# A change to a kernel

A Trainium2 kernel in raw Bass. Each change is traced through the code before it is run; then its result is given, and at the end why.

## The inputs

From the reference program:

~~~python
kernel_name = 'mk_vit_tower_cls_d1_tok_img1024_r4_6f9102'
~~~

The reference program's inputs, by name, type and shape:

~~~text
x: float32 [16, 3, 256, 256]
cls_tok: float32 [1, 1, 256]
L0_tok_scharr: float32 [2, 1, 3, 3]
L0_attn_WQ: float32 [256, 256]
L0_attn_WK: float32 [256, 256]
L0_attn_WV: float32 [256, 256]
L0_ffn_norm_gamma: float32 [256]
L0_ffn_slot_norm_gamma: float32 [256]
L0_ffn_slot_embeds: float32 [8, 128, 256]
L0_ffn_w1: float32 [8, 256, 1024]
L0_ffn_b1: float32 [8, 1024]
L0_ffn_w2: float32 [8, 1024, 256]
L0_ffn_b2: float32 [8, 256]
~~~

## The kernel

This version passes the check below. Parts that the changes do not touch are left out, as marked.

~~~python
import concourse.bass as bass
from concourse import mybir
from contextlib import ExitStack
def vit_tower(
    nc: bass.Bass,
    x: bass.AP,
    cls_tok: bass.AP,
    scharr: bass.AP,
    wq: bass.AP,
    wk: bass.AP,
    wv: bass.AP,
    norm_gamma: bass.AP,
# ... lines 13 to 19 left out
):
# ... lines 21 to 29 left out
    R = x.shape[2] // P
# ... lines 31 to 35 left out
    G = 4
    NG = B // G
    J = DH // P
    IT = 2 * G
# ... lines 40 to 51 left out
    with ctx:
# ... lines 53 to 151 left out
        w1_lo, w1_hi, hT_hi, hT_lo, w2_hi, w2_lo, eo_f, xrow, gray = phase(
            ("w1_lo", [P, J // 2, C, 2 * P], f32r), ("w1_hi", [P, J // 2, C, 2 * P], f32r),
            ("hT_hi", [P, RING, W], f32r), ("hT_lo", [P, RING, W], f32r),
            ("w2_hi", [P, 2, 2, D], f32r), ("w2_lo", [P, 2, 2, D], f32r), ("eo_f", [P, 2 * W], f32),
            ("xrow", [P, CH, R * D], f32), ("gray", [P, R + 2, XW], f32))
        _, cT_hi0, cT_hi1, cT_lo1, oT, _, cT_lo0 = phase(
            ("next_x", [P, 2, R * D + 2 * C * NT], f32),
            ("cT_hi0", [P, E, NT], f32r), ("cT_hi1", [P, E, NT], f32r), ("cT_lo1", [P, E, NT], f32r),
            ("oT", [P, 2, C, NT], f32), ("gap", [P, 952], f32), ("cT_lo0", [P, E, NT], f32r))
# ... lines 161 to 164 left out
        acc_bank = [bank(k).rearrange("p (r w) -> p r w", r=R) for k in (6, 7)]
# ... lines 166 to 185 left out
        conv_done = sem("conv_done")
# ... lines 187 to 222 left out
        y_split = sem("y_split")
# ... lines 224 to 229 left out
        cexp_ready = sem("cexp_ready")
        lT_ready = sem("lT_ready")
# ... lines 232 to 259 left out
        ccls_copied = sem("ccls_copied")
# ... lines 261 to 272 left out
        def apart(eng):
            eng.sem_inc(passed, 1)
# ... lines 275 to 279 left out
        def _(sp):
# ... lines 281 to 296 left out
            def load_image(t, i):
                sp.wait_ge(gray_done, t)
                apart(sp)
# ... lines 300 to 307 left out
            def load_w1(g, e, q, w=None):
                n, k = (g * E + e) * (J // 2) + q, q % 2
                sp.wait_ge(w1_split, n + 1)
                apart(sp)
                sp.dma_start(w1_in[:, k, :, :], w1[e if w is None else w].rearrange("(c p) h -> p c h", p=P)
                             [:, :, 2 * q * P:(2 * q + 2) * P]).then_inc(w1_loaded[k], 16)
            def load_w2(g, e, q):
                n, k = (g * E + e) * (J // 2) + q, q % 2
                sp.wait_ge(w2_split, n + 1)
                apart(sp)
                sp.dma_start(w2_in[:, k, :, :], w2[e].rearrange("(j p) d -> p j d", p=P)
                             [:, 2 * q:2 * q + 2, :]).then_inc(w2_loaded[k], 16)
            def load_b2(g, e):
                sp.wait_ge(eo_summed, g * E + e + 1)
                apart(sp)
# ... lines 323 to 329 left out
            def group(g, last):
                def experts(pair, final):
                    t = g * G + 2 + pair
                    for odd in range(2):
                        e = pair * 2 + odd
                        for q in range(J // 2):
                            if q < J // 2 - 2:
                                load_w1(g, e, q + 2)
                            elif not (final and odd):
                                load_w1(g, e + 1, q + 2 - J // 2)
                            elif not last:
                                load_w1(g, E, q + 2 - J // 2, 0)
                            load_w2(g, e, q)
                            if not last and not odd and q == 1:
                                sp.wait_ge(slots_split, (g + 1) * IT * C)
                                apart(sp)
                                load_image(t, t + G - 2)
                            if not last and odd and q == 0:
                                load_halo(t)
                        load_b2(g, e)
                with sp.Fori(0, E // 2 - 1) as pair:
                    experts(pair, False)
# ... lines 352 to 357 left out
                apart(sp)
# ... lines 359 to 365 left out
        def _(pool):
# ... lines 367 to 382 left out
            def group(g, last):
# ... lines 384 to 392 left out
                for b in range(G):
                    n = g * G + b
                    pool.wait_ge(clsv_ready, n + 1)
                    apart(pool)
# ... lines 397 to 412 left out
        def _(pe):
            def mm3(o, w_hi, w_lo, x_hi, x_lo, first, last, shared=False):
                nc.tensor.matmul(o, w_lo, x_hi, start=first, stop=False, skip_group_check=shared)
                nc.tensor.matmul(o, w_hi, x_lo, start=False, stop=False, skip_group_check=shared)
                return nc.tensor.matmul(o, w_hi, x_hi, start=False, stop=last, skip_group_check=shared)
            def transpose(o, i):
                return nc.tensor.transpose(o, i, ident[0:i.shape[0], 0:i.shape[0]])
            def conv(s, k, r):
# ... lines 421 to 426 left out
                for dy in range(3):
                    shift, row = divmod(r + dy - 1, R)
                    for dx in range(3):
                        m = nc.tensor.matmul(acc_bank[k][:, r, :],
# ... lines 431 to 582 left out
            def disp_lT(g, i):
                pe.wait_ge(lsb_ready, (g * IT + i) * R + R)
                for a in range(HE):
# ... lines 586 to 591 left out
                    if a % 2:
                        m.then_inc(lT_ready, 1)
# ... lines 594 to 608 left out
            def disp_slots(g, i):
                b, k = i // 2, i % 2
                pe.wait_ge(y_split, g * G + b + 1)
# ... lines 612 to 685 left out
            def group(g, last):
# ... lines 687 to 749 left out
                if not last:
# ... lines 751 to 759 left out
        def _(act):
# ... lines 761 to 765 left out
            def edge_abs(t, b, acc):
                act.wait_ge(conv_done, t + 1)
# ... lines 768 to 772 left out
            def pe_edge_abs(s):
                act.wait_ge(pe_conv_done, s + 1)
                nc.scalar.activation(edge[:, 2 * s, :, :], acc_bank[0], ACT.Abs)
                nc.scalar.activation(acc_bank[1], acc_bank[1], ACT.Abs).then_inc(pe_abs_done, 1)
# ... lines 777 to 879 left out
            def disp_lsb(g, i):
                b = i // 2
                if b >= 2:
                    act.wait_ge(lT_ready, (g * IT + i - 3) * 2)
                    act.wait_ge(cexp_ready, (g * G + b - 1) * R)
# ... lines 885 to 889 left out
            def disp_cexp(g, b, rs=range(R)):
                n = g * G + b
                for r in rs:
                    act.wait_ge(cneg_ready, n * R + r + 1)
                    nc.scalar.activation(cexp[:, b, r, :], lsb[:, b % 2, r, :], ACT.Exp,
                                         bias=cneg[:, r:r + 1],
                                         accum_out=csum[:, b * R + r:b * R + r + 1]).then_inc(cexp_ready, 1)
# ... lines 897 to 921 left out
            def disp_slots(g, i):
                for c in range(C):
                    act.wait_ge(slots_ready, (g * IT + i) * C + c + 1)
                    copy(slot_view(slot_hi, i, c), bank(6 + c).rearrange("p (e m) -> p e m", m=P),
                         scale=gam[:, c:c + 1]).then_inc(slots_rounded, 1)
            def gelu(g, e, j):
                t = (g * E + e) * J + j
                k = j % RING
                act.wait_ge(hidden_ready, t + 1)
                nc.scalar.activation(bank(k), bank(k), ACT.Gelu, bias=b1T[:, bass.ds(e * J + j, 1)])\
                  .then_inc(gelu_done, 1)
                act.wait_ge(gelu_done, t + 1)
                act.wait_ge(tile_free, t + 1)
                copy(hT_hi[:, k, :], bank(k)).then_inc(hT_rounded, 1)
            def round_w1(g, e, q):
                n, k = (g * E + e) * 2 + q // 2, q % 2
                act.wait_ge(w1_loaded[k], 16 * n + 16)
                copy(w1_hi[:, q, :, :], w1_in[:, k, :, :]).then_inc(w1_rounded, 1)
            def expert_hi(g, e):
                act.wait_ge(eo_summed, g * E + e + 2)
                copy(slot_hi[:, e, :], eo_f[:, :]).then_inc(eo_rounded, 1)
            def comb_cT(g, b):
                n = g * G + b
                for k in range(E // 2):
                    act.wait_ge(cT_ready, n * E // 2 + k + 1)
                    if b >= 2:
                        act.wait_ge(outT_ready, (n - 1) * C)
                    copy(cT_hi[b % 2][:, 2 * k:2 * k + 2, 0:NQ],
                         bank(k).rearrange("p (e n) -> p e n", e=2)).then_inc(cT_rounded, 1)
            def comb_oT(g, b):
                n = g * G + b
                for c in range(C):
                    act.wait_ge(outT_ready, n * C + c + 1)
                    if b >= 2:
                        act.wait_ge(fin_ready, n - 1)
                    copy(ocls[:, c, b:b + 1], bank(4 + c)[:, NQ:NQ + 1])
                    copy(oT[:, b % 2, c, :], bank(4 + c)[:, 0:NT]).then_inc(outT_copied, 1)
            def root1(g):
                act.wait_ge(ve1_ready, g + 1)
                nc.scalar.activation(sd1[:, :], ve1[:, :], ACT.Sqrt).then_inc(sd1_ready, 1)
            root1(0)
            attn_front(0, 0)
            attn_front(0, 1)
            def group(g, last):
                attn_g(g, 0)
                attn_v(g, 0)
                for b in range(G):
                    if b >= 1:
                        attn_pT(g, b - 1)
                        attn_cls(g, b - 1)
                    if b < G - 1:
                        attn_g(g, b + 1)
                    if b == G - 1:
                        disp_sqrt(g, 0)
                    attn_exp(g, b)
                    if b < G - 1:
                        attn_v(g, b + 1)
                    if b < G - 2:
                        attn_front(g, b + 2)
                disp_yT(g, 0)
                attn_pT(g, G - 1)
                attn_cls(g, G - 1)
                disp_lsb(g, 0)
                disp_lsb(g, 1)
                disp_yT(g, 1)
                disp_exp(g, 0)
                disp_y(g, 0)
                disp_lsb(g, 2)
                disp_d(g, 0)
                disp_exp(g, 1)
                disp_cexp(g, 0)
                for i in range(IT):
                    if i == IT - 1:
                        gelu(g, 0, 0)
                    disp_slots(g, i)
                    if i % 2 and i + 3 < IT:
                        disp_yT(g, (i + 3) // 2)
                    if i + 1 < IT:
                        disp_d(g, i + 1)
                    if i == 0:
# ... lines 1002 to 1011 stand in the diff
                        disp_y(g, i // 2 + 1)
                    if i == 2 or i == 4:
# ... lines 1014 to 1025 stand in the diff
                        round_w1(g, e, 3)
                    if j in (3, 5, 7) and not final:
                        round_w1(g, e + 1, j // 2 - 1)
                def experts(pair, final):
                    for odd in range(2):
                        e = pair * 2 + odd
                        for j in range(2, J + 2):
                            if j < J:
                                tile(e, j, final and odd)
                            elif not (final and odd):
                                tile(e + 1, j - J, False)
                            if j == 2 and not odd and not last:
# ... lines 1038 to 1044 stand in the diff
                        expert_hi(g, e)
                tile(0, 1, False)
                with act.Fori(0, E // 2 - 1) as pair:
                    experts(pair, False)
                experts(E // 2 - 1, True)
                for b in range(G):
                    if b < G - 1:
                        comb_cT(g, b + 1)
                    if b == 0 and not last:
                        root1(g + 1)
                    comb_oT(g, b)
                if not last:
                    attn_front(g + 1, 0)
                    attn_front(g + 1, 1)
            over_groups(act, group)
        @block.vector
        def _(dve):
            STT = nc.vector.scalar_tensor_tensor
            f = lambda t: t.bitcast(f32)
            def lo(o, value, hi):
                return nc.vector.tensor_tensor(o, value, f(hi), ALU.subtract)
            class Link:
                def __init__(self, s, base):
                    self.s, self.base, self.n = s, base, 0
                def mark(self, ins):
                    self.n += 1
                    ins.then_inc(self.s, 1)
                def wait(self):
                    dve.wait_ge(self.s, self.base + self.n)
                def __call__(self, ins):
                    self.mark(ins)
                    self.wait()
            T_LINKS = 13
            def gray_sum(o, first, px, link):
                link(STT(first, px[:, 1, :].rearrange("p (r w) -> p r w", r=R), GRAY_W[1], first,
                         ALU.mult, ALU.add))
                return STT(o, px[:, 2, :].rearrange("p (r w) -> p r w", r=R), GRAY_W[2], first,
                           ALU.mult, ALU.add)
            def gray_rest(t, acc, link):
                dve.wait_ge(gray_first, t + 1)
                gray_sum(gray[:, 1:R + 1, 1:D + 1], acc[0], xrow, link).then_inc(gray_done, 1)
            def pe_gray_rest(s, link):
                dve.wait_ge(pe_gray_first, s + 1)
                gray_sum(gray_p[:, s, :, 1:D + 1], first_p[:, s, :].rearrange("p (r w) -> p r w", r=R),
                         x_p, link).then_inc(pe_gray_done, 1)
            def conv_tap(t, tap, accs, link):
                dy, dx = divmod(tap, 3)
                if tap == 0:
                    dve.wait_ge(halo_loaded, 64 * t + 64)
                    dve.wait_ge(gray_done, t + 1)
                src = gray[:, dy:dy + R, dx:dx + D]
                for k, acc in enumerate(accs):
                    w = taps[:, 9 * k + tap:9 * k + tap + 1]
                    if tap == 0:
                        m = nc.vector.tensor_scalar(acc, src, w, None, ALU.mult)
                    else:
                        m = STT(acc, src, w, acc, ALU.mult, ALU.add)
                if tap == 8:
                    m.then_inc(conv_done, 1)
                else:
                    link(m)
            def edge_sum(t, b, acc, link):
                dve.wait_ge(abs_done, t + 1)
                e = edge[:, b, :, :]
                link(nc.vector.tensor_tensor(e, acc[1], e, ALU.add))
            def pe_edge_sum(s, link):
                dve.wait_ge(pe_abs_done, s + 1)
                e = edge[:, 2 * s, :, :]
                nc.vector.tensor_tensor(e, acc_bank[1], e, ALU.add).then_inc(pe_edge_summed, 1)
                dve.wait_ge(pe_edge_summed, s + 1)
            def edge_stats(b, link):
                for r in range(R):
                    link(nc.vector.bn_stats(st1[:, r, :], edge[:, b, r, :]))
                apart(dve)
                for r in range(R):
                    m = nc.vector.bn_aggr(mv1_b[:, r, :], st1[:, r, :])
                link(m)
                nc.vector.tensor_copy(mv1[:, bass.ds(b * R, R), :], mv1_b[:, :, :]).then_inc(edge_done, 1)
            link = Link(disp_link, 0)
            tokens = Link(token_link, 0)
# ... lines 1125 to 1158 left out
            for tap in range(0, 2):
                conv_tap(0, tap, acc_sbuf[0], tokens)
# ... lines 1161 to 1169 left out
            for tap in range(2, 4):
                conv_tap(0, tap, acc_sbuf[0], tokens)
# ... lines 1172 to 1175 left out
            for tap in range(4, 6):
                conv_tap(0, tap, acc_sbuf[0], tokens)
# ... lines 1178 to 1182 left out
            edge_stats(0, tokens)
# ... lines 1184 to 1192 left out
            for tap in range(6, 9):
                conv_tap(0, tap, acc_sbuf[0], tokens)
# ... lines 1195 to 1208 left out
            for tap in range(0, 7):
                conv_tap(1, tap, acc_sbuf[1], tokens)
# ... lines 1211 to 1222 left out
            edge_sum(0, 1, acc_sbuf[0], tokens)
            edge_stats(1, tokens)
            for tap in range(7, 9):
                conv_tap(1, tap, acc_sbuf[1], tokens)
            pe_edge_sum(1, tokens)
            edge_stats(2, tokens)
            edge_sum(1, 3, acc_sbuf[1], tokens)
            edge_stats(3, tokens)
# ... lines 1231 to 1276 left out
            def attn_res(g, b, link):
# ... lines 1278 to 1290 left out
                apart(dve)
# ... lines 1292 to 1308 left out
            def disp_y(g, b):
                n, k = g * G + b, b % 2
                if b >= 2:
                    dve.wait_ge(yT_ready, n - 1)
                    dve.wait_ge(y_split, n - 1)
# ... lines 1314 to 1320 left out
            def disp_split_y(g, b):
                n, k = g * G + b, b % 2
                dve.wait_ge(y_rounded, n + 1)
                lo(y_lo[:, k, :, :], y[:, k, :, :], y_hi[:, k, :, :]).then_inc(y_split, 1)
# ... lines 1325 to 1328 left out
            def disp_max(g, b, link, rs=range(R)):
                n = g * G + b
                for r in rs:
                    dve.wait_ge(lsb_ready, (g * IT + 2 * b + 1) * R + r + 1)
                    if b >= 1:
                        dve.wait_ge(cexp_ready, n * R)
# ... lines 1335 to 1337 left out
            def disp_maxT(g, i, link):
                for q in range(2):
                    e0 = i % 2 * HE + 2 * q
                    dve.wait_ge(lT_ready, (g * IT + i) * 2 + q + 1)
# ... lines 1342 to 1429 left out
            def group(g, last):
# ... lines 1431 to 1436 left out
                        attn_rinv(g, b - 1, link)
                        attn_pT(g, b - 1)
                    attn_mask(g, b, link)
                    if b < G - 1:
                        attn_g(g, b + 1)
                    else:
                        disp_norm(g, 0, link)
                        disp_y(g, 0)
                        disp_yT(g, 0)
                    if b >= 1:
                        attn_res(g, b - 1, link)
                    if b == G - 2:
                        disp_vars(g, 0)
                    if b < G - 1:
                        attn_v(g, b + 1)
                    if b < G - 2:
                        attn_front(g, b + 2)
                    if b < G - 3:
                        attn_xhat(g, b + 3, link)
                attn_rinv(g, G - 1, link)
                attn_pT(g, G - 1)
                disp_y(g, 1)
                attn_res(g, G - 1, link)
                disp_vars(g, 1)
                assert link.n == A_LINKS
                link = Link(disp_link, SETUP_LINKS + g * L_LINKS)
                disp_maxT(g, 0, link)
                disp_yT(g, 1)
                disp_scale(g, 0, link)
                disp_split_y(g, 0)
                disp_maxT(g, 1, link)
                disp_d(g, 0)
                disp_max(g, 0, link)
                disp_scale(g, 1, link)
                for i in range(IT):
                    if i == 2:
                        disp_y(g, 3)
                    if i % 2 and i // 2 + 1 < G:
                        disp_split_y(g, i // 2 + 1)
                    if i % 2 and i + 3 < IT:
                        disp_yT(g, (i + 3) // 2)
                    if i == IT - 3:
                        disp_slots(g, i)
                        disp_d(g, i + 1)
                        disp_maxT(g, i + 2, link)
                    elif i + 2 < IT:
                        disp_maxT(g, i + 2, link)
                        disp_d(g, i + 1)
                    if i == IT - 1:
                        dve.wait_ge(slots_ready, (g + 1) * IT * C)
                        round_w2(g, 0, 0)
                        split_hidden(g, 0, 0)
                    if i != IT - 3:
                        disp_slots(g, i)
                    if i == 0:
                        disp_norm(g, 1, link)
                        disp_y(g, 2)
                    if i == IT - 2:
                        disp_d(g, i + 1)
                    if i + 2 < IT:
                        disp_scale(g, i + 2, link)
                    if i + 1 < IT and i > 0:
                        disp_max(g, (i + 1) // 2, link, [1 - i % 2])
                assert link.n == L_LINKS
                def experts(pair, final):
                    t = g * G + 2 + pair
                    link = Link(token_link, TOKEN_LINKS + (t - 2) * T_LINKS)
                    for odd in range(2):
                        e = pair * 2 + odd
                        for j in range(2, J + 2):
                            if j < J:
                                split_hidden(g, e, j)
                            elif not (final and odd):
                                split_hidden(g, e + 1, j - J)
                            if j in (3, 5):
                                round_w2(g, e, j // 2 + 1)
                            if j == 7 and not (final and odd):
                                round_w2(g, e + 1, 0)
                            step = odd * J + j - 2
                            if last:
# ... lines 1517 to 1537 stand in the diff
                if not last:
                    nc.vector.memset(gray[:, :, :], 0.0).then_inc(halo_zero, 1)
                with dve.Fori(0, E // 2 - 1) as pair:
                    experts(pair, False)
                experts(E // 2 - 1, True)
                comb_cls(1)
                nc.vector.reciprocal(crinv[:, :], csum[:, :]).then_inc(crinv_ready, 1)
                dve.wait_ge(crinv_ready, g + 1)
                for b in range(G):
                    if b < G - 1:
                        comb_cT(g, b + 1)
                    if b == 0 and not last:
                        first_tokens(g + 1, None)
                    if b >= 1:
                        comb_fin(g, b - 1)
                if not last:
                    attn_front(g + 1, 0)
                    attn_front(g + 1, 1)
                comb_fin(g, G - 1)
                dve.wait_ge(fcls_ready, g + 1)
                dve.wait_ge(cls_stored, 16 * g + 1)
                STT(fcls[:, :], ps[0:G, 512 * 7:512 * 7 + D], rcls[0:G, :], hcls_b[0:G, :], ALU.mult, ALU.add)\
                    .then_inc(fcls_done, 1)
            over_groups(dve, group)
_INS = ['x', 'cls_tok', 'L0_tok_scharr', 'L0_attn_WQ', 'L0_attn_WK', 'L0_attn_WV', 'L0_ffn_norm_gamma',
        'L0_ffn_slot_norm_gamma', 'L0_ffn_slot_embeds', 'L0_ffn_w1', 'L0_ffn_b1', 'L0_ffn_w2', 'L0_ffn_b2']
_OUTS = [((16, 257, 256), 'float32')]
def kernel(**inputs):
    import numpy as _np
    import concourse.bacc as _bacc
    from concourse import mybir as _mybir
    from concourse.bass_utils import run_bass_kernel_spmd as _run
    nc = _bacc.Bacc("TRN2", target_bir_lowering=False, num_devices=1)
    arrays, args = {}, []
    for name in _INS:
        a = _np.ascontiguousarray(inputs[name])
        arrays[f"in_{name}_dram"] = a
        args.append(nc.dram_tensor(f"in_{name}_dram", a.shape, _mybir.dt.from_np(a.dtype), kind="ExternalInput").ap())
    for i, (shape, dtype) in enumerate(_OUTS):
        dt = _mybir.dt.from_np(_np.dtype(dtype))
        args.append(nc.dram_tensor(f"out_{i}_dram", shape, dt, kind="ExternalOutput").ap())
    vit_tower(nc, *args)
    r = _run(nc, [arrays], core_ids=[0])
    got = tuple(r.results[0][f"out_{i}_dram"] for i in range(len(_OUTS)))
    return got[0]
~~~

## The check

Each version is built for the chip and then run in the instruction-level simulator with its race detector on. The run must end, and the outputs must be finite and agree with the reference within bounds. A version can fail by a data race, a semaphore race, a deadlock, NaN or inf, wrong values, a read of memory that it has not written, or a refusal by the build. The simulator fills memory that was never written with NaN and refuses most reads of bytes that still belong to an earlier tile.

## Change 1, to the kernel above

~~~diff
--- before.py
+++ after.py
@@ -1002,10 +1002,17 @@
                         disp_sqrt(g, 1)
                     if i == IT - 2:
                         round_w1(g, 0, 2)
+                    if i == IT - 3:
+                        disp_cexp(g, G - 2, [1])
+                        act.wait_ge(y_split, (g + 1) * G)
+                        act.wait_ge(lT_ready, (g + 1) * IT * 2)
+                        act.wait_ge(cexp_ready, (g * G + G - 1) * R)
+                        round_w1(g, 0, 0)
+                        round_w1(g, 0, 1)
                     if i + 2 < IT:
                         disp_exp(g, i + 2)
-                    if i == 3 or i == 5:
-                        disp_cexp(g, i // 2, [1])
+                    if i == 3:
+                        disp_cexp(g, 1, [1])
                     if i + 3 < IT:
                         disp_lsb(g, i + 3)
                     if i % 2 == 0 and i // 2 + 1 < G:
@@ -1014,12 +1021,6 @@
                         disp_cexp(g, i // 2, [0])
                     if i == IT - 2:
                         disp_cexp(g, G - 1)
-                    if i == IT - 3:
-                        act.wait_ge(y_split, (g + 1) * G)
-                        act.wait_ge(lT_ready, (g + 1) * IT * 2)
-                        act.wait_ge(cexp_ready, (g * G + G - 1) * R)
-                        round_w1(g, 0, 0)
-                        round_w1(g, 0, 1)
                 def tile(e, j, final):
                     gelu(g, e, j)
                     if j == 1:
@@ -1038,7 +1039,7 @@
                                 act.wait_ge(edge_done, g * G + G + pair)
                                 act.wait_ge(halo_zero, 4 + g)
                                 gray_start(g * G + 2 + pair, acc_bank)
-                            if j == 7 and odd and not last:
+                            if j == 8 and odd and not last:
                                 edge_abs(g * G + 2 + pair, pair, acc_bank)
                         if final and odd:
                             comb_cT(g, 0)
@@ -1517,21 +1518,26 @@
                                 continue
                             if step == 1:
                                 gray_rest(t, acc_bank, link)
-                            if 4 <= step < 13 and step != 7:
+                            if step in (4, 5):
                                 conv_tap(t, step - 4, acc_bank, link)
-                            if step == 14:
-                                edge_sum(t, pair, acc_bank, link)
-                            if step == 15:
-                                edge_stats(pair, link)
+                            if 8 <= step < 14:
+                                conv_tap(t, step - 5, acc_bank, link)
                         expert_sum(g, e)
                         if final and odd:
+                            if not last:
+                                dve.wait_ge(conv_done, t + 1)
+                                apart(dve)
                             comb_cls(0)
                             comb_cT(g, 0)
                         else:
                             round_w2(g, e + 1, 1)
                         if not last and not odd:
-                            conv_tap(t, 3, acc_bank, link)
+                            conv_tap(t, 2, acc_bank, link)
                         expert_lo(g, e)
+                        if not last and odd:
+                            edge_sum(t, pair, acc_bank, link)
+                            apart(dve)
+                            edge_stats(pair, link)
                     assert last or link.n == T_LINKS
                 split_hidden(g, 0, 1)
                 round_w2(g, 0, 1)
~~~

### Trace

1. Hunks in order.
 - ACT dispatch loop, `i == IT - 3` (i = 5): `disp_cexp(g, 2, [1])`, the waits on `y_split`, `lT_ready` and `cexp_ready`, and `round_w1(g,0,0)` and `(0,1)` now stand before `disp_exp(g, 7)`. Touches `cexp`, `csum`, `lsb`, `w1_in`, `w1_hi[:, 0:2]`.
 - The old i = 5 `disp_cexp` and the old late block go.
 - ACT experts: `edge_abs` moves from j == 7 to j == 8 of the odd expert. Touches PSUM banks 6, 7, `edge`, `conv_done`, `abs_done`.
 - DVE experts: taps at steps 4, 5, one after the even `expert_sum`, then steps 8 to 13. `edge_sum` and `edge_stats` move behind `expert_lo` of the odd expert. A wait on `conv_done` is added before `comb_cls(0)` and `comb_cT(g, 0)`.

2. Constants. `round_w1` has n = (g*E+e)*2 + q//2, so J//2 = 4 and J = 8. `disp_cexp(..., [1])` completes a pair, so R = 2. B = 16, G = 4, IT = 8. `t = g*G + 2 + pair` gives E//2 = 4, E = 8. Steps run 0 to 7 for the even expert and 8 to 15 for the odd one.

3. Can the early ACT waits deadlock at i = 5? `y_split >= 4(g+1)` needs DVE `disp_split_y(g, 3)`, run at DVE i = 5. It waits `y_rounded`, which ACT's `disp_y(g, i//2+1)` at i = 4 supplies. Before it, DVE i = 4 has `disp_maxT(6)`, `disp_d(5)`, `disp_slots(4)`, `disp_scale(6)` and `disp_max(2, [1])`. The like-named ACT calls `disp_d(g, 5)`, `disp_slots(g, 4)` and `disp_exp(g, 6)` all stand at ACT i = 4 or earlier. `disp_max(2, [1])` waits `cexp_ready >= n*R`, met by batch 1, finished at ACT i = 3. This wait closes as far as printed.

4. `lT_ready >= 16(g+1)` needs `disp_lT(g, 7)` on PE, which waits `lsb_ready` for i = 7. ACT issues `disp_lsb(g, 7)` at i = 4. Its own printed waits are `lT_ready` up to (8g+4)*2 and `cexp_ready >= (4g+2)*2`, both earlier. The remaining question is whether PE reaches `disp_lT(7)` without `disp_exp(7)`. DVE's `disp_maxT(g, 7)` waits exactly on `lT_ready` at (8g+7)*2+2 = 16(g+1), and runs before `disp_scale(g, 7)`. An exponential of tile 7 uses that maximum, so lT(7) should precede it. The body of `disp_exp` and the PE order are left out, so this is strong but not complete.

5. `cexp_ready >= (4g+3)*2` counts batches 0 to 2. ACT emits batch 2 r = 0 at i = 4 and r = 1 just above the wait. That r = 1 waits `cneg_ready`, from DVE `disp_max(2, [1])` at its i = 4, already traced. For r = 0, `disp_max(2, [0])` is at DVE i = 3. The order of `cexp_ready` increments stays 0, 1, 2, 3, and each piece is emitted once: i = 3 keeps `disp_cexp(g, 1, [1])`. Closed.

6. Does the early write of `w1_hi[:, 0:2]` overrun live bytes? The three waits that guarded it travel with it. The new overlap candidate is `disp_exp(7)` and what it reads. Its result is consumed later by `disp_scale(7)` and the slot matmuls; the old block did not wait for those, so the result cannot lie there in a passing version. The inputs of the exponential are unprinted; an input in these bytes with its last reader in `disp_exp(7)` remains a small risk. Rounds keep the order q = 0, 1, 2, 3, since q = 2 is at i = 6. `w1_loaded` depends only on earlier SP loads and `w1_split`.

7. Taps. Step 4 gives 0, step 5 gives 1, the even tail gives 2, steps 8 to 13 give 3 to 8. Every tap appears once, ascending. Each non-final tap is linked, and tap 0 still sits at step 4 with its halo wait, so SP's order is unaffected. Links per pair: gray 1, taps 8, `edge_sum` 1, `edge_stats` R + 1 = 3, total 13 = `T_LINKS`. The assertion stands after the moved calls. Closed.

8. ACT at odd j = 8 waits `conv_done >= t+1`. DVE marks it at step 13, that is j = 7, after `split_hidden(e, 7)`, whose ACT tile is already issued. DVE reaches `edge_sum` after `expert_lo`; ACT's matching work is `edge_abs`, then `expert_hi`, which waits `eo_summed`, marked by the preceding `expert_sum`. No cycle. The next pair's `gray_start` on ACT waits `edge_done >= g*G+G+pair`, and DVE marks it before starting the next pair, so writes of banks 6, 7 follow the `edge_sum` read. Middle pair, g = 0, pair 1: it waits 5, four from setup plus pair 0. Closed.

9. Final pair. Does `comb_cT(g, 0)` overwrite gray while taps read it? With C = 2, W = 512, RING = 4, CH = 3, the phase offsets are `w1_hi` 8192, `hT_hi` 16384, `hT_lo` 24576, `w2_hi` 32768, `w2_lo` 36864, `eo_f` 40960, `xrow` 45056, `gray` 51200. In the next phase NT = 258 gives `next_x` 12352 bytes, three cT tiles of 8256, `oT` 4128 and the gap 3808: `cT_lo0` starts at 45056, exactly at `xrow`, and ends at 53312, inside `gray`. These sizes are inferred, but the fit explains the gap.

10. So `cT_lo0` overlays `xrow` and the first gray rows. Formerly `edge_sum`'s wait on `abs_done` proved the taps complete. Now the added `dve.wait_ge(conv_done, t + 1)` does. The Trainium skill's VectorE page says the DRAIN does not make dependent same-engine accesses safe, so this wait matters. `conv_done` is on tap 8 of the second accumulator; its partner for the first accumulator is issued just before, on the same strict-FIFO engine, and ACT already trusts that mark. `xrow` was last read by `gray_sum`, ordered through `gray_done` at tap 0. Closed under the inferred layout.

11. The moved `edge_sum` reads `acc_bank[1]`, bank 7, after `comb_cls(0)`. The final class product also lands in bank 7: `ps[0:G, 512 * 7:...]`. Can PE write it early? `comb_cls(1)` on DVE follows the whole expert block, including the linked `edge_stats`. A class product needing both halves is therefore ordered. The printed comb copies use banks 0 to 3 and 4 + c. The PE waits and the bodies of `comb_cls` are left out, so a PE write to bank 6 or 7 guarded only by the last `eo_summed`, or a PE wait on `edge_done` feeding `comb_cls(0)`, cannot be excluded; no printed line shows either.

12. `edge`, `st1`, `mv1_b` and `mv1` are not in the printed expert and comb phase lists. `first_tokens(g + 1, None)` comes later on DVE. For the last group the step loop skips via `continue`, and both new blocks sit under `not last`. Closed.

13. Weighing. No certain fault appears. The riskiest access is `cT_lo0` over gray, closed by the new `conv_done` wait; next is the late bank 7 read, bounded by `comb_cls(1)` but resting partly on unprinted PE waits. The forecast is a pass, with a race on bank 7 as the leading alternative.

Verdict before the run: it passes the check (chance of passing: 73 in 100).

### Result

The version passed the check.

## Why change 1 passed

A near version failed with a data race:

~~~text
RaceCondition: Single-core race (core 0)
WRITE(cT_lo0) without proper synchronization with prior op READ(gray) which is DVE instruction #603, but this WRITE is only synchronized with DVE instructions through #601.
Prior Instruction I-7599 : DVE TensorScalarPtr out=[dt.float32@ps_set+3584:[[4096, 128], [1, 512]]] in=[dt.float32@gray_set+518:[[1032, 128], [258, 2], [1, 256]], dt.float32@taps_set+17:[[18, 128], [1, 1]], dt.float32@ps_set+3584:[[4096, 128], [1, 512]]] op0=AluOpType.mult reverse0=False op1=AluOpType.add reverse1=False apply_transpose=False is_tensor_scalar_addr=False is_scalar_tensor_tensor=True is_tensor_tensor_scan=False negate_second_output=False  update:S[conv_done]++1
[cut]
~~~

From that version to this one:

~~~diff
--- before.py
+++ after.py
@@ -1525,4 +1525,7 @@
                         expert_sum(g, e)
                         if final and odd:
+                            if not last:
+                                dve.wait_ge(conv_done, t + 1)
+                                apart(dve)
                             comb_cls(0)
                             comb_cT(g, 0)
@@ -1534,4 +1537,5 @@
                         if not last and odd:
                             edge_sum(t, pair, acc_bank, link)
+                            apart(dve)
                             edge_stats(pair, link)
                     assert last or link.n == T_LINKS
~~~

The easiest break is the last pair of a group that is not the last. The change moves `edge_sum`, with its `abs_done` wait, behind `comb_cT(g, 0)`. That wait used to prove the taps complete.

The two `phase` lists place `cT_lo0` at bytes 45056 to 53312 of each partition and `gray` at 51200 to 55328, counted from the phase start, with `RING` inferred as 4. `cT_lo0` therefore covers the first 528 floats of `gray`.

The near version differs by `dve.wait_ge(conv_done, t + 1)` and two `apart(dve)` calls. Its message names WRITE(cT_lo0) against READ(gray) in DVE #603, with synchronization only through #601. That read starts at float 518, row 2 and column 2. With `taps_set+17` and `ps_set+3584` it is tap 8 of the second accumulator, in bank 7. Its row run of floats 518 to 773 meets the overlay in 518 to 527.

The instruction carries `update:S[conv_done]++1`, so the added wait covers the named read. The rule comes from the message: reuse of bytes that a DVE instruction reads needs synchronization with that reader, and issuing later does not count. The writer's engine is not printed; DVE is likely.

Links cover the reads of taps 0 to 7. Tap 8 on the first accumulator has no link; it is issued just before the named instruction on the same in-order engine, so the same wait covers it. The link total stays 1 + 8 + 1 + 3 = 13.

The trace in hindsight. The forecast was right. Steps 9 and 10 decided it: the layout recounts to 45056 and 53312, and the added wait is the line that the near run shows to be needed.

Step 10 is too wide in "the DRAIN does not make dependent same-engine accesses safe". The VectorE page states this for a same-engine read-after-write, while the near fault is a write after a read.

Steps 4, 6 and 11 rested on left-out bodies of `disp_exp`, `comb_cls` and the PE code. The pass settles their doubts for the simulator: no deadlock at the earlier ACT waits, no reported race on `w1_hi`, and none on bank 7. It settles nothing about the chip, which was not run.

To carry over. When a reader's completion wait moves later in a schedule, check which overlaid buffer is written in between, and put a wait on the last reader's own semaphore before that write.
